# A change to a kernel

A Trainium2 kernel in raw Bass. Each change is traced through the code before it is run; then its result is given, and at the end why.

## The kernel

This version passes the check below. Parts that the changes do not touch are left out, as marked.

~~~python
import concourse.bass as bass
from concourse import mybir
from contextlib import ExitStack
P = 128
LOT = 3
WIN = 16
HALF = 64
LOTS = 11
GROUPS = ((0, 4), (4, 8), (8, 11))
NBANK = 6
NBANK1 = 3
SUB = 8
SPAN = 4
PAD_DST = 60000.0
class Dims:
    def __init__(self, n, e, d, rel):
        self.n, self.e, self.d, self.rel = n, e, d, rel
        self.nb = d // P
        self.cps = LOT * LOTS
        self.chunks = -(-e // P)
        self.segs = -(-self.chunks // self.cps)
        self.tiles = -(-(n + HALF) // P)
        self.kt = -(-(self.segs + 1) * LOTS // P)
        self.ncol = self.kt * P * LOT
# ... lines 25 to 30 stand in the diff
        return
    eng.wait_ge(sem, value)
def wait_alone(eng, sem, value, mark):
    eng.wait_ge(sem, value)
    eng.sem_inc(mark, 1)
def program(nc, x, src, dst, etype, w0, b0, w1, b1, out):
    f32, bf16, i32 = mybir.dt.float32, mybir.dt.bfloat16, mybir.dt.int32
    ALU, ACT, AX = mybir.AluOpType, mybir.ActivationFunctionType, mybir.AxisListType
    D = Dims(x.shape[0], src.shape[0], x.shape[1], w0.shape[0])
    N, E, DF, R, NB, KT, T = D.n, D.e, D.d, D.rel, D.nb, D.kt, D.tiles
    DF3 = 3 * DF
    LIM = 2 * P
    table0 = nc.dram_tensor("table0", (T * P, DF3), bf16).ap()
    table1 = nc.dram_tensor("table1", (T * P, DF3), bf16).ap()
    x1_d = nc.dram_tensor("x1_d", (T * P, DF), f32).ap()
    ends_d = nc.dram_tensor("ends_d", (2, D.ncol + SPAN), f32).ap()
    offs_d = nc.dram_tensor("offs_d", (KT, P), i32).ap()
    whole = ExitStack()
    with whole:
        def sb(name, shape, dt, ctx=whole):
            return ctx.enter_context(nc.sbuf_tensor(name, shape, dt))
        def sem(name, ctx=whole):
            return ctx.enter_context(nc.semaphore(name))
# ... lines 54 to 57 left out
        iota = sb("iota", [P, R * WIN], bf16)
        LE = LOT * P
        eps = sb("eps", [P, 1], f32)
# ... lines 61 to 63 left out
        arena = sb("arena", [P, max(WEND + D.ncol // 2, T * DF3 // 2)], f32)
        xres = arena[:, 0:T * DF].rearrange("p (t d) -> p t d", d=DF)
        w0t = arena[:, T * DF:WEND].rearrange("p (r b d) -> p r b d", r=R, b=NB)
        hs_all = arena[:, 0:T * DF3 // 2].bitcast(bf16).rearrange("p (t d) -> p t d", d=DF3)
# ... lines 68 to 76 left out
        ps_slot = whole.enter_context(nc.psum_tensor("ps_slot", [P, 6, 512], f32))
        ps_proj = whole.enter_context(nc.psum_tensor("ps_proj", [P, 512], f32))
        ps_aux = whole.enter_context(nc.psum_tensor("ps_aux", [P, 512], f32))
        with ExitStack() as pro:
            names = ("ld_e", "ld_x", "ld_w", "ld_c", "const", "memx", "edge", "etp", "ecp", "epse", "offw",
                     "offrd", "wtp", "wcp", "stat", "agg", "sd", "rstd", "nbias", "h32", "hi", "r1", "mid",
# ... lines 83 to 89 stand in the diff
            er = [sb(f"er{i}", [P, KT, LE], i32, pro) for i in range(3)]
            ef = [sb(f"ef{i}", [P, KT, LE], f32, pro) for i in range(4)]
            flat = [e[:, :, :].rearrange("p k j -> p (k j)") for e in er]
            inw, wid = ef[3], flat[1]
            dstT = flat[0].bitcast(f32)
            KC = KT * LOT
            ends = sb("ends", [P, 2, KC], f32, pro)
# ... lines 97 to 106 left out
            chunk_id = sb("chunk_id", [P, KT], i32, pro)
            seg_i = sb("seg_i", [P, KT], i32, pro)
            small = sb("small", [P, 6, KT], f32, pro)
            relT = sb("relT", [KT, P], i32, pro)
# ... lines 111 to 113 left out
            mv = sb("mv", [P, T, 2], f32, pro)
            rs = sb("rs", [P, T], f32, pro)
            nb = sb("nb", [P, T], f32, pro)
            h32 = sb("h32", [P, NH, DF], f32, pro)
            r1 = sb("r1", [P, NH, DF], f32, pro)
            hs = sb("hs", [P, NH, DF3], bf16, pro)
            full = E // (P * LE)
            rest_rows = (E - full * P * LE) // LE
            rest = E - full * P * LE - rest_rows * LE
            assert full == KT - 1
            n_edma = 2 + (1 if rest else 0)
            FULLT = (N - HALF) // P
            block = pro.enter_context(nc.Block())
            @block.sync
            def _(eng):
                wait(eng, S["padm"], 3)
                for a, r in zip((dst, src, etype), er):
                    eng.dma_start(r[:, 0:full, :], a[0:full * P * LE].rearrange("(k p j) -> p k j", p=P, j=LE)).then_inc(S["ld_e"], 16)
                    o = full * P * LE
                    eng.dma_start(r[0:rest_rows, full, :], a[o:o + rest_rows * LE].rearrange("(p j) -> p j", j=LE)).then_inc(S["ld_e"], 16)
                    if rest:
                        o += rest_rows * LE
                        eng.dma_start(r[rest_rows:rest_rows + 1, full, 0:rest], a[o:o + rest].rearrange("(p j) -> p j", p=1)).then_inc(S["ld_e"], 16)
                wait(eng, S["ends"], 1)
                wait(eng, S["padf"], 1)
                eng.dma_start(ends_d[:, D.ncol:D.ncol + SPAN], padf[:, :]).then_inc(S["endw"], 16)
                for i in range(2):
                    eng.dma_start(ends_d[i, 0:D.ncol].rearrange("(k p q) -> p k q", p=P, q=LOT),
                                  ends[:, i, :].rearrange("p (k q) -> p k q", q=LOT)).then_inc(S["endw"], 16)
                wait(eng, S["endw"], 48)
                for i, (r, o) in enumerate(((1, 0), (0, 1), (0, SPAN))):
                    eng.dma_start(near[:, i, :], ends_d[r, o:o + D.ncol].rearrange("(p c) -> p c", p=P)).then_inc(S["near"], 16)
                def window_starts():
                    wait(eng, S["rel"], 1)
                    eng.dma_start(offs_d, relT[:, :]).then_inc(S["offw"], 16)
                    wait(eng, S["offw"], 16)
                    row = offs_d.rearrange("(o k) p -> o (k p)", o=1)[:, 0:D.segs * LOTS].rearrange("o (s j) -> o s j", j=LOTS)
                    eng.dma_start(offr[:, :, 0:LOTS], row).then_inc(S["offrd"], 16)
                for t in range(T):
                    wait(eng, S["hi"], t + 1)
# ... lines 154 to 160 stand in the diff
                wait(eng, S["offrd"], 16)
                wait(eng, S["near"], 48)
            @block.scalar
            def _(eng):
                wait(eng, S["memx"], 2)
                eng.dma_start(xres[HALF:P, 0, :], x[0:HALF, :]).then_inc(s_x[0], 16)
                for li, (a, b) in enumerate(XL):
                    lo_t, hi_t = max(a, 1), min(b, FULLT + 1)
                    if hi_t > lo_t:
                        eng.dma_start(xres[:, lo_t:hi_t, :], x[lo_t * P - HALF:hi_t * P - HALF, :].rearrange("(t p) d -> p t d", p=P)).then_inc(s_x[li], 16)
                    if b == T:
                        eng.dma_start(xres[0:D.last_rows, T - 1, :], x[N - D.last_rows:N, :]).then_inc(s_x[li], 16)
                eng.dma_start(wld[:, :, :, :], w0.rearrange("r (b p) i -> p r b i", p=P)).then_inc(S["ld_w"], 16)
                eng.dma_start(w1s[:, :, :], w1.rearrange("(b p) o -> p b o", p=P)).then_inc(S["ld_c"], 16)
# ... lines 175 to 195 stand in the diff
                eng.memset(er[0][:, full, :], int(PAD_DST)).then_inc(S["padm"], 1)
                eng.memset(er[1][:, full, :], 0).then_inc(S["padm"], 1)
                eng.memset(er[2][:, full, :], 0).then_inc(S["padm"], 1)
                eng.memset(xres[:, 0, :], 0.0).then_inc(S["memx"], 1)
                eng.memset(xres[:, T - 1, :], 0.0).then_inc(S["memx"], 1)
                eng.iota(chunk_id[:, :], [[P, KT]], base=0, channel_multiplier=1).then_inc(S["const"], 1)
# ... lines 202 to 204 left out
                for m in (ident, identb):
                    eng.affine_select(out=m[:, :], in_=m[:, :], compare_op=ALU.not_equal, fill=1.0, base=0,
                                      pattern=[[-1, P]], channel_multiplier=1).then_inc(S["const"], 1)
                eng.iota(iota[:, :], [[1, R * WIN]], base=0, channel_multiplier=0,
                         allow_small_or_imprecise_dtypes=True).then_inc(S["const"], 1)
                eng.memset(ones[:, :], 1.0).then_inc(S["const"], 1)
                eng.memset(onef[:, :], 1.0).then_inc(S["const"], 1)
                eng.memset(onec[:, :], 1.0)
# ... lines 213 to 225 stand in the diff
                ne = [0]
                def step(ins):
# ... lines 228 to 255 stand in the diff
                        last = eng.bn_stats(st6[:, t, :], xres[:, t, :])
                    last.then_inc(S["stat"], 1)
                    wait(eng, S["stat"], li + 1)
# ... lines 259 to 265 stand in the diff
                    eng.scalar_tensor_tensor(nb[:, a:b], mv[:, a:b, 0], -1.0, rs[:, a:b], ALU.mult, ALU.mult).then_inc(S["nbias"], 1)
                copies = []
                for dest in (idxT[:, :], dstT, keyT[0], keyT[1]):
                    for k in range(KT):
                        d = dest[:, k * P * LOT:(k + 1) * P * LOT].rearrange("p (l q) -> p q l", q=LOT)
                        copies.append((d, ps_slot[:, len(copies) % 6, 0:LE].rearrange("p (q l) -> p q l", q=LOT)))
                copies.append((relT[:, :], ps_slot[0:KT, len(copies) % 6, 0:P]))
                for r in range(R):
                    copies.append((w0t[:, r, :, :].rearrange("p b o -> p (b o)"), ps_slot[:, len(copies) % 6, 0:NB * DF]))
                n_edge = len(copies) - R
                def copy(i):
                    wait(eng, S["etp"], i + 1)
                    ins = eng.tensor_copy(copies[i][0], copies[i][1])
                    ins.then_inc(S["ecp"], 1)
# ... lines 280 to 296 stand in the diff
                wait(eng, S["ecp"], 2 * KT)
                step(eng.tensor_scalar(wid, idxT[:, :], -(P - 1) / 2.0, 1.0 / P, ALU.add, ALU.mult))
                step(eng.scalar_tensor_tensor(klo[:, :], wid, -float(P), idxT[:, :], ALU.mult, ALU.add))
                step(eng.tensor_scalar(mkey[:, :], wid, float(SUB), None, ALU.mult))
                step(eng.tensor_scalar(wid, dstT, HALF - (SUB - 1) / 2.0, 1.0 / SUB, ALU.add, ALU.mult))
                step(eng.scalar_tensor_tensor(klo[:, :], wid, float(P), klo[:, :], ALU.mult, ALU.add))
                step(eng.scalar_tensor_tensor(mkey[:, :], wid, -float(SUB), mkey[:, :], ALU.mult, ALU.add))
                step(eng.scalar_tensor_tensor(mkey[:, :], dstT, float(HALF), mkey[:, :], ALU.add, ALU.add))
                wait(eng, S["wst"], 1)
                step(eng.tensor_copy(wst[:, :], wst_i[:, :]))
                for i in range(KC):
                    last = eng.tensor_scalar(below[:, i, :], wst[:, :], ends[:, 1, i:i + 1], None, ALU.is_gt)
                last.then_inc(S["below"], 1)
                step(eng.tensor_scalar(inw[:, :, :], ef[2][:, :, :], 0.0, None, ALU.is_ge))
                step(eng.scalar_tensor_tensor(inw[:, :, :], ef[2][:, :, :], float(WIN), inw[:, :, :], ALU.is_lt, ALU.mult))
                step(eng.tensor_reduce(nbad[:, 0:1], inw[:, :, :], AX.XY, ALU.add))
                wait(eng, S["near"], 48)
                step(eng.tensor_tensor(bad[:, 0, :], near[:, 1, :], near[:, 0, :], ALU.is_lt))
                step(eng.tensor_scalar(wi[:, :, :], near[:, 0::2, :], HALF - (SUB - 1) / 2.0, 1.0 / SUB, ALU.add, ALU.mult))
                step(eng.tensor_copy(wf[:, :, :], wi[:, :, :]))
                step(eng.tensor_tensor(bad[:, 1, :], wf[:, 1, :], wf[:, 0, :], ALU.is_le))
                step(eng.scalar_tensor_tensor(bad[:, 1, :], near[:, 2, :], PAD_DST, bad[:, 1, :], ALU.is_lt, ALU.mult))
                step(eng.tensor_tensor(bad[:, 2, :], ends[:, 1, :], ends[:, 0, :], ALU.is_le))
                step(eng.scalar_tensor_tensor(bad[:, 2, :], ends[:, 0, :], PAD_DST, bad[:, 2, :], ALU.is_lt, ALU.mult))
                step(eng.tensor_reduce(nbad[:, 1:2], bad[:, :, :], AX.XY, ALU.add))
                eng.tensor_tensor(cnt_in[:, :], nbad[:, 0:1], nbad[:, 1:2], ALU.subtract).then_inc(S["inw"], 1)
# ... lines 323 to 327 left out
            def _(eng):
                wait(eng, S["const"], 7)
                wait(eng, S["edge"], 1)
# ... lines 331 to 339 left out
                eng.transpose(ps_slot[0:KT, n % 6, 0:P], small[:, 2, :], ident[:, :]).then_inc(S["etp"], 1)
# ... lines 341 to 368 left out
def finishing(nc, D, layer, V, ctx, path):
# ... lines 370 to 372 left out
    R = D.rel if first else 1
    NB, DF, DF3, T = D.nb, D.d, 3 * D.d, D.tiles
    xres, ps_proj, dinv = V["xres"], V["ps_proj"], V["dinv"]
    def sb(name, shape, dt):
        return ctx.enter_context(nc.sbuf_tensor(f"{name}_{path}{layer}", shape, dt))
    def sem(name):
        return ctx.enter_context(nc.semaphore(f"{path}{layer}_{name}"))
    tile_in = sb("tile_in", [P, NB, R, P], f32)
    st6 = sb("st6", [P, 6], f32)
    mv = sb("mv", [P, 2], f32)
# ... lines 383 to 386 left out
    h32 = sb("h32", [P, DF], f32)
    r1 = sb("r1", [P, DF], f32) if first else None
    hs = sb("hs", [P, DF3], bf16) if first or path == "g" else None
# ... lines 390 to 396 left out
    E = {k: sem("e_" + k) for k in ("stat", "agg", "cnt", "v2", "sd", "r2", "a", "ab", "h32", "hi", "r1",
                                    "mid", "lo", "st", "y", "z", "o", "self_mm", "deg", "xin")}
    def tile_io(eng, t, n=None):
        n = t if n is None else n
        if first:
            wait(eng, E["hi"], n + 1)
            wait(eng, E["mid"], n + 1)
            wait_alone(eng, E["lo"], n + 1, s_mark[1])
            eng.dma_start(V["table1"][bass.ds(t * P, P), :], hs[:, :]).then_inc(E["st"], 16)
            eng.dma_start(V["x1_d"][bass.ds(t * P, P), :], x1[:, :]).then_inc(E["st"], 16)
            wait_alone(eng, E["st"], 32 * (n + 1), s_mark[1])
        else:
            eng.dma_start(x1[:, :], V["x1_d"][bass.ds(t * P, P), :]).then_inc(E["xin"], 16)
            wait_alone(eng, E["z"], n + 1, s_mark[1])
            if isinstance(t, int) and t == 0:
                eng.dma_start(V["out"][0:HALF, :], z[HALF:P, :]).then_inc(E["o"], 16)
            elif isinstance(t, int) and t == T - 1:
                eng.dma_start(V["out"][D.n - D.last_rows:D.n, :], z[0:D.last_rows, :]).then_inc(E["o"], 16)
            else:
                eng.dma_start(V["out"][bass.ds(t * P - HALF, P), :], z[:, :]).then_inc(E["o"], 16)
            wait(eng, E["xin"], 16 * (n + 1))
            wait_alone(eng, E["o"], 16 * (n + 1), s_mark[1])
    def finish_act(eng, t):
# ... lines 420 to 422 left out
        eng.activation(r2[:, :], v2[:, :], ACT.Sqrt).then_inc(E["sd"], 1)
        wait(eng, E["ab"], t + 1)
        eng.activation(h32[:, :], x1[:, :], ACT.Relu, scale=ab[:, 0:1], bias=ab[:, 1:2]).then_inc(E["h32"], 1)
        wait(eng, E["h32"], t + 1)
        wait(eng, E["st"], 32 * t)
        eng.activation(hs[:, 0:DF], h32[:, :], ACT.Copy).then_inc(E["hi"], 1)
        wait(eng, E["r1"], t + 1)
        eng.activation(hs[:, DF:2 * DF], r1[:, :], ACT.Copy).then_inc(E["mid"], 1)
    def finish_dve(eng, t, n=None):
        n = t if n is None else n
        if first:
            wait(eng, s_proj, n + 1)
            wait(eng, E["st"], 32 * t)
            eng.tensor_tensor(x1[:, :], ps_proj[:, 0:DF], xres[:, t, :], ALU.add).then_inc(s_x1, 1)
# ... lines 437 to 441 left out
            eng.bn_aggr(mv[:, :], st6[:, :]).then_inc(E["agg"], 1)
            wait(eng, E["agg"], t + 1)
            eng.tensor_scalar(v2[:, 0:1], mv[:, 1:2], 1e-5, None, ALU.add).then_inc(E["v2"], 1)
            wait(eng, E["sd"], t + 1)
# ... lines 446 to 448 left out
            eng.tensor_tensor(ab[:, 0:1], r2[:, 0:1], r2[:, 1:2], ALU.mult).then_inc(E["a"], 1)
            wait(eng, E["a"], t + 1)
            eng.scalar_tensor_tensor(ab[:, 1:2], mv[:, 0:1], -1.0, ab[:, 0:1], ALU.mult, ALU.mult).then_inc(E["ab"], 1)
            wait(eng, E["h32"], t + 1)
            wait(eng, E["hi"], t + 1)
            eng.tensor_tensor(r1[:, :], h32[:, :], hs[:, 0:DF], ALU.subtract).then_inc(E["r1"], 1)
            wait(eng, E["r1"], t + 1)
            wait(eng, E["mid"], t + 1)
            eng.tensor_tensor(hs[:, 2 * DF:DF3], r1[:, :], hs[:, DF:2 * DF], ALU.subtract).then_inc(E["lo"], 1)
# ... lines 458 to 460 left out
    def finish_steps(eng, t, n):
        def scale():
            wait(eng, s_proj, n + 1)
            eng.scalar_tensor_tensor(y[:, :], ps_proj[:, 0:DF], dinv[:, bass.ds(t, 1)], V["bias1"][:, :],
                                     ALU.mult, ALU.add).then_inc(s_x1, 1)
        def leaky():
            wait(eng, s_x1, n + 1)
            eng.scalar_tensor_tensor(h32[:, :], y[:, :], 0.2, y[:, :], ALU.mult, ALU.max).then_inc(E["y"], 1)
        def residual():
# ... lines 470 to 472 left out
            eng.tensor_tensor(z[:, :], h32[:, :], x1[:, :], ALU.add).then_inc(E["z"], 1)
        return [scale, leaky, residual]
    def project(eng, t, part, act_share=True):
# ... lines 476 to 494 left out
def aggregate_relations(nc, D, V):
    f32, bf16, i32 = mybir.dt.float32, mybir.dt.bfloat16, mybir.dt.int32
    ALU, ACT, AX = mybir.AluOpType, mybir.ActivationFunctionType, mybir.AxisListType
    layer = 0
    R = D.rel
    NQ = D.nb * R + 1
    AQ = R
    NB, DF, DF3, T, CPS, SEGS = D.nb, D.d, 3 * D.d, D.tiles, D.cps, D.segs
    W = R * WIN
    LIM = 2 * P
    AW = LIM + WIN
    idxT, key, offr, iota, ps_slot, ps_aux, dinv = (V[k] for k in ("idxT", "key", "offr", "iota", "ps_slot", "ps_aux", "dinv"))
    with ExitStack() as ctx:
        def sb(name, shape, dt):
            return ctx.enter_context(nc.sbuf_tensor(f"{name}_{layer}", shape, dt))
        def sem(name):
            return ctx.enter_context(nc.semaphore(f"s{layer}_{name}"))
        acc = sb("acc", [P, NQ, AW], f32)
        onehot = sb("onehot", [P, CPS, W], bf16)
        onedst = sb("onedst", [P, CPS, WIN], bf16)
        rows = sb("rows", [P, CPS, DF3], bf16)
        stage = sb("stage", [P, CPS], i32)
        scr = sb("scr", [P, P], f32)
        F = finishing(nc, D, layer, V, ctx, "s")
        tile_in, hs, E, s_proj, s_x1, s_cpv, s_cpa, s_mark = (
            F[k] for k in ("tile_in", "hs", "E", "s_proj", "s_x1", "s_cpv", "s_cpa", "s_mark"))
# ... lines 521 to 523 left out
        s_oh = sem("onehot")
        s_pe = sem("lot")
        s_acc = sem("acc")
        s_sha = sem("shift_act")
        s_shv = sem("shift_dve")
        s_tla = sem("tail_act")
# ... lines 530 to 535 stand in the diff
            return j - NBANK if j >= NBANK else max(k for k in range(LOTS) if k % NBANK == j) - LOTS
        block = ctx.enter_context(nc.Block())
        @block.gpsimd
        def _(eng):
            def body(s):
                for g in range(3):
                    wait_alone(eng, s_stage, s * 3 + g + 1, s_mark[0])
                    for c in chunks_of(g):
                        eng.indirect_dma_start(rows[:, c, :], None, V["table"],
                                               bass.IndirectOffsetOnAxis(ap=stage[:, c:c + 1], axis=0)).then_inc(s_rows[g], 16)
            body(0)
            body(1)
            with eng.Fori(2, SEGS) as s:
                body(s)
        @block.sync
        def _(eng):
            F["tile_io"](eng, 0)
# ... lines 553 to 559 stand in the diff
                wait(eng, s_pe, (s - 1) * LOTS + GROUPS[g][1])
                r = chunks_of(g)
                eng.activation(stage[:, r.start:r.stop], idxT[:, bass.ds(s * CPS + r.start, len(r))], ACT.Copy).then_inc(s_stage, 1)
            def boundary(s):
                wait(eng, s_acc, (s + 1) * LOTS)
                wait(eng, s_proj, s)
                eng.activation(tile_in[:, 0, :, :], acc[:, 0:AQ, 0:P], ACT.Copy).then_inc(s_cpa, 1)
                wait(eng, s_cpa, s + 1)
                eng.activation(acc[:, 0:AQ, 0:P], acc[:, 0:AQ, P:LIM], ACT.Copy).then_inc(s_sha, 1)
                wait(eng, s_sha, s + 1)
                eng.activation(acc[:, 0:AQ, P:P + WIN], acc[:, 0:AQ, LIM:AW], ACT.Copy).then_inc(s_tla, 1)
                wait(eng, s_tla, s + 1)
                eng.activation(acc[:, 0:AQ, P + WIN:AW], V["ident"][:, 0:1].unsqueeze(1).to_broadcast([P, R, P]), ACT.Copy,
                               scale=0.0).then_inc(s_bnd, 1)
# ... lines 574 to 589 left out
        def _(eng):
            def build_onehot(s, g):
                wait(eng, s_pe, (s - 1) * LOTS + GROUPS[g][1])
# ... lines 593 to 604 left out
            def accumulate(s, g, off):
                for j in range(*GROUPS[g]):
# ... lines 607 to 610 left out
                    part = ps_slot[:, j % NBANK, 0:NQ * WIN].rearrange("p (q w) -> p q w", w=WIN)
                    eng.tensor_tensor(win, part, win, ALU.add).then_inc(s_acc, 1)
            def boundary(s, shift=True):
                wait(eng, s_acc, (s + 1) * LOTS if shift else SEGS * LOTS)
                wait(eng, s_proj, s)
                own = slice(AQ if shift else 0, NQ)
                eng.tensor_tensor(scr[:, :], acc[:, NQ - 1, 0:P], V["ident"][:, :], ALU.mult).then_inc(E["cnt"], 1)
# ... lines 618 to 620 left out
                eng.tensor_reduce(dinv[:, bass.ds(s, 1)], scr[:, :], AX.X, ALU.add).then_inc(E["deg"], 1)
                if shift:
                    wait(eng, s_cpv, s + 1)
                    eng.tensor_copy(acc[:, own, 0:P], acc[:, own, P:LIM]).then_inc(s_shv, 1)
                    wait(eng, s_shv, s + 1)
                    eng.tensor_copy(acc[:, own, P:P + WIN], acc[:, own, LIM:AW]).then_inc(s_tlv, 1)
                    wait(eng, s_tlv, s + 1)
                    eng.memset(acc[:, own, P + WIN:AW], 0.0).then_inc(s_bndv, 1)
            def body(s):
# ... lines 630 to 637 left out
                boundary(s)
                if not (isinstance(s, int) and s == 0):
                    F["finish_dve"](eng, s - 1)
            eng.memset(acc[:, :, :], 0.0).then_inc(s_zero, 1)
            build_onehot(0, 0)
            body(0)
# ... lines 644 to 653 stand in the diff
            def group(s, g):
                wait(eng, s_rows[g], (s + 1) * (16 * len(chunks_of(g))))
                wait(eng, s_oh, s * 3 + g + 1)
                for j in range(*GROUPS[g]):
                    wait(eng, s_acc, s * LOTS + last_use(j) + 1)
                    o = ps_slot[:, j % NBANK, :]
                    lot = range(j * LOT, (j + 1) * LOT)
# ... lines 661 to 665 left out
                    for c in lot:
                        last = eng.matmul(o[:, NB * W:NB * W + WIN], V["ones"][:, :], onedst[:, c, :],
# ... lines 668 to 681 left out
def aggregate_mixed(nc, D, V):
    f32, bf16, f16, i32 = mybir.dt.float32, mybir.dt.bfloat16, mybir.dt.float16, mybir.dt.int32
    ALU, ACT = mybir.AluOpType, mybir.ActivationFunctionType
    NB, DF, DF3, T, CPS, TG = D.nb, D.d, 3 * D.d, D.tiles, D.cps, D.tg
    assert D.td == TG and TG >= 4
    LIM = 2 * P
    AW = LIM + WIN
# ... lines 689 to 692 left out
    idxT, key, offr, iota, ps_slot, ps_aux, hs_all = (
        V[k] for k in ("idxT", "key", "offr", "iota", "ps_slot", "ps_aux", "hs_all"))
    with ExitStack() as ctx:
        def sb(name, shape, dt):
            return ctx.enter_context(nc.sbuf_tensor(f"{name}_1", shape, dt))
        def sem(name):
            return ctx.enter_context(nc.semaphore(f"s1_{name}"))
        acc = sb("acc", [P, NB, AW], f32)
        onehot = sb("onehot", [P, CPS, WIN], bf16)
        rows = sb("rows", [P, CPS, DF3], bf16)
# ... lines 703 to 706 left out
        hot_m = sb("hot_m", [P, 2, SPAN, MW], bf16)
        counts = [sb(f"counts{i}", [P, T, P], bf16) for i in range(2)]
        lo_key = sb("lo_key", [P, 2, SPAN], f32)
        dsum = sb("dsum", [P, DF], f32)
        F = finishing(nc, D, 1, V, ctx, "s")
# ... lines 712 to 718 stand in the diff
        s_pe = sem("lot")
        s_acc = sem("acc")
        s_shv = sem("shift_dve")
        s_tlv = sem("tail_dve")
        s_bndv = sem("boundary_dve")
# ... lines 724 to 730 left out
        def chunks_of(g):
            return range(LOT * GROUPS[g][0], LOT * GROUPS[g][1])
        def last_use(j):
            return j - NBANK1 if j >= NBANK1 else max(k for k in range(LOTS) if k % NBANK1 == j) - LOTS
        def at_least(s, k):
            return not isinstance(s, int) or s >= k
# ... lines 737 to 741 left out
                body(s, 0)
                body(s + 1, 1)
            if (TG - 2) % 2:
                body(TG - 1, (TG - 1) % 2)
        def gathered(s):
# ... lines 747 to 753 stand in the diff
        LAST = T // 8
        SHARE = [w * (T - LAST) // NW for w in range(NW)] + [T]
        block = ctx.enter_context(nc.Block())
        @block.gpsimd
        def _(eng):
            eng.iota(iota_m[:, :], [[1, MW]], base=0, channel_multiplier=0,
                     allow_small_or_imprecise_dtypes=True).then_inc(s_iota, 1)
            eng.iota(kk[:, :], [[P, D.nsub]], base=TG * NW * P, channel_multiplier=0,
                     allow_small_or_imprecise_dtypes=True).then_inc(s_iota, 1)
            def body(s, _):
                for g in range(3):
                    wait_alone(eng, s_stage, s * 3 + g + 1, s_mark[0])
                    for c in chunks_of(g):
                        eng.indirect_dma_start(rows[:, c, :], None, V["table"],
                                               bass.IndirectOffsetOnAxis(ap=stage[:, c:c + 1], axis=0)).then_inc(s_rows[g], 16)
            steps(body, eng)
# ... lines 770 to 776 stand in the diff
                F["tile_io"](eng, *dense(s))
            F["tile_io"](eng, *gathered(TG))
            F["tile_io"](eng, *dense(TG))
            F["tile_io"](eng, *dense(TG + 1))
        @block.scalar
        def _(eng):
            def put_stage(s, g):
                wait(eng, s_pe, (s - 1) * LOTS + GROUPS[g][1])
                r = chunks_of(g)
                eng.activation(stage[:, r.start:r.stop], idxT[:, bass.ds(s * CPS + r.start, len(r))], ACT.Copy).then_inc(s_stage, 1)
            def copy_sum(s):
                wait(eng, s_sum, s - 1)
                wait(eng, s_dt, s - 1)
                eng.activation(dsum[:, :], ps_slot[:, SUM_BANK, 0:DF], ACT.Copy).then_inc(s_ds, 1)
            def take_dense(s):
# ... lines 792 to 794 left out
                eng.activation(tile_in[:, :, 0, :], ps_aux[:, 0:NB * P].rearrange("p (b w) -> p b w", b=NB), ACT.Copy).then_inc(s_cpv, 1)
            def body(s, buf):
                if at_least(s, 2):
                    copy_sum(s)
                for w in range(NW):
# ... lines 800 to 802 left out
                    eng.activation(counts[buf][:, :, w * SUB:(w + 1) * SUB],
                                   ps_slot[:, COUNT_BANKS[w % 2], 0:MW].rearrange("p (t d) -> p t d", d=SUB), ACT.Copy).then_inc(s_ev, 1)
                    if w in ENDS:
                        put_stage(s + 1, ENDS[w])
                    if w == 2 and at_least(s, 2):
# ... lines 808 to 815 left out
        def _(eng):
            def build_onehot(s, g):
                wait(eng, s_pe, (s - 1) * LOTS + GROUPS[g][1])
                r = chunks_of(g)
                k = key[:, bass.ds(s * CPS + r.start, len(r))]
                eng.tensor_tensor(onehot[:, r.start:r.stop, :], iota[:, 0:WIN].unsqueeze(1).to_broadcast([P, len(r), WIN]),
                                  k.unsqueeze(2).to_broadcast([P, len(r), WIN]), ALU.is_equal).then_inc(s_oh, 1)
# ... lines 823 to 825 left out
            def accumulate(s, j, off):
# ... lines 827 to 831 left out
                eng.tensor_tensor(win, part, win, ALU.add).then_inc(s_acc, 1)
            def build_hot(s, w, first_chunk):
                wait(eng, s_cnt, s * NW + w - 1)
                eng.tensor_scalar(lo_key[:, w % 2, :], V["klo"][:, bass.ds(first_chunk, SPAN)], kk[:, bass.ds(s * NW + w, 1)], None,
                                  ALU.subtract).then_inc(s_lo, 1)
# ... lines 837 to 839 left out
                eng.tensor_tensor(hot_lo[:, w % 2, :, :], iota[:, :].unsqueeze(1).to_broadcast([P, SPAN, P]),
                                  lo_key[:, w % 2, :].unsqueeze(2).to_broadcast([P, SPAN, P]), ALU.is_equal).then_inc(s_hot, 1)
            def boundary(s, n):
                wait(eng, s_acc, (s + 1) * LOTS)
                wait(eng, s_proj, n)
                wait(eng, E["self_mm"], s + 1)
                eng.tensor_tensor(tile_in[:, :, 0, :], acc[:, :, 0:P],
                                  ps_aux[:, 0:NB * P].rearrange("p (b w) -> p b w", b=NB), ALU.add).then_inc(s_cpv, 1)
                wait(eng, s_cpv, n + 1)
                eng.tensor_copy(acc[:, :, 0:P], acc[:, :, P:LIM]).then_inc(s_shv, 1)
                wait(eng, s_shv, s + 1)
                eng.tensor_copy(acc[:, :, P:P + WIN], acc[:, :, LIM:AW]).then_inc(s_tlv, 1)
                wait(eng, s_tlv, s + 1)
                eng.memset(acc[:, :, P + WIN:AW], 0.0).then_inc(s_bndv, 1)
            def body(s, _):
                off = values(offr[0:1, s, 0:LOTS], LIM, "the window starts are clamped to 0..LIM when they are computed")
                finish = (F["finish_steps"](eng, *gathered(s)) if at_least(s, 1) else []) + (
                    F["finish_steps"](eng, *dense(s)) if at_least(s, 2) else [])
                for w in range(NW):
                    if w % 8 == 0:
                        firsts = values(V["subr"][0:1, s, w:w + 8], D.chunks, "they count chunks")
# ... lines 861 to 865 left out
                    if 0 <= j < LOTS:
# ... lines 867 to 872 left out
                boundary(s, 2 * s - 1 if at_least(s, 1) else 0)
# ... lines 874 to 876 left out
            build_onehot(0, 0)
            steps(body, eng)
            F["finish_dve"](eng, *gathered(TG))
            for s in (TG, TG + 1):
                F["finish_dve"](eng, *dense(s))
# ... lines 882 to 890 stand in the diff
                        last = eng.matmul(ps_aux[:, b * P:(b + 1) * P], hs_all[:, s, p * DF + b * P:p * DF + (b + 1) * P],
                                          V["identb"][:, :], start=(p == 0), stop=(p == 2))
                last.then_inc(E["self_mm"], 1)
            def sum_lot(s, j):
                g = GROUP_OF[j]
# ... lines 896 to 898 left out
                wait(eng, s_acc, s * LOTS + last_use(j) + 1)
                o = ps_slot[:, j % NBANK1, :]
                lot = range(j * LOT, (j + 1) * LOT)
                for b in range(NB):
                    for c in lot:
                        for p in range(3):
                            last = eng.matmul(o[:, b * WIN:(b + 1) * WIN], rows[:, c, p * DF + b * P:p * DF + (b + 1) * P],
                                              onehot[:, c, :], start=(c == lot[0] and p == 0), stop=(c == lot[-1] and p == 2))
                last.then_inc(s_pe, 1)
            def count(s, w):
                wait(eng, s_hot, s * NW + w + 1)
                wait(eng, s_ev, s * NW + w - 1)
                for j in range(SPAN):
                    last = eng.matmul(ps_slot[:, COUNT_BANKS[w % 2], 0:MW], hot_lo[:, w % 2, j, :], hot_m[:, w % 2, j, :],
                                      start=(j == 0), stop=(j == SPAN - 1))
# ... lines 914 to 919 stand in the diff
                for t in range(SHARE[w], SHARE[w + 1]):
                    for p in range(3):
                        eng.matmul(o, counts[1 - buf][:, t, :], hs_all[:, t, p * DF:(p + 1) * DF], start=(t == 0 and p == 0), stop=False)
                if w == NW - 1:
                    for p in range(3):
                        last = eng.matmul(o, V["identb"][:, :], hs_all[:, TG + s - 1, p * DF:(p + 1) * DF], start=False, stop=(p == 2))
# ... lines 926 to 929 left out
            def transpose_sum(s):
                wait(eng, s_ds, s - 1)
                wait(eng, s_cpv, dense(s)[1])
                for b in range(NB):
                    last = eng.transpose(ps_aux[:, b * P:(b + 1) * P], dsum[:, b * P:(b + 1) * P], V["ident"][:, :])
                last.then_inc(s_dt, 1)
            def body(s, buf):
                for w in range(NW):
                    count(s, w)
                    if w == 0 and at_least(s, 1):
                        project(gathered(s)[1])
                    if w == 1 and at_least(s, 2):
                        transpose_sum(s)
                    if 0 <= w - LOT_AT < LOTS:
                        sum_lot(s, w - LOT_AT)
                    if at_least(s, 1):
                        multiply(s, buf, w)
                    if w == 4 and at_least(s, 2):
# ... lines 948 to 959 left out
def aggregate_any(nc, D, layer, V):
    f32, bf16, i32 = mybir.dt.float32, mybir.dt.bfloat16, mybir.dt.int32
    ALU, AX = mybir.AluOpType, mybir.AxisListType
    first = layer == 0
    R = D.rel if first else 1
    NB, DF, DF3, T, E_, CH = D.nb, D.d, 3 * D.d, D.tiles, D.e, D.chunks
# ... lines 966 to 972 left out
    with ExitStack() as ctx:
        def sb(name, shape, dt):
            return ctx.enter_context(nc.sbuf_tensor(f"{name}_a{layer}", shape, dt))
        def sem(name):
            return ctx.enter_context(nc.semaphore(f"a{layer}_{name}"))
        F = finishing(nc, D, layer, V, ctx, "g")
        tile_in, hs, E = F["tile_in"], F["hs"], F["E"]
# ... lines 980 to 990 left out
        s_c = sem("const")
        s_ch = sem("chain")
        s_pad, s_zero, s_copy = sem("pad"), sem("zero"), sem("copy")
# ... lines 994 to 997 left out
        def chunks(body, eng):
# ... lines 999 to 1001 left out
        def tiles(body, eng):
# ... lines 1003 to 1006 left out
        with nc.Block() as block:
            @block.gpsimd
            def _(eng):
# ... lines 1010 to 1015 left out
                def body(c):
                    wait_alone(eng, s_idx, c + 1, F["s_mark"][0])
                    eng.indirect_dma_start(grow[:, :], None, V["table"], bass.IndirectOffsetOnAxis(ap=idx[:, 0:1], axis=0)).then_inc(s_row, 16)
# ... lines 1019 to 1029 left out
            def _(eng):
# ... lines 1031 to 1039 left out
                def body(c):
# ... lines 1041 to 1043 left out
                    for a, row, col in ((dst_p, drow, dcol), (typ_p, trow, tcol)):
                        part = a[bass.ds(c * P, P)]
                        eng.dma_start(row[:, :], part.rearrange("(o p) -> o p", o=1).to_broadcast([P, P])).then_inc(s_ld, 16)
# ... lines 1047 to 1050 left out
            def _(eng):
                n = [0]
                def step(ins, at=0):
                    n[0] += 1
                    ins.then_inc(s_ch, 1)
                    wait(eng, s_ch, at + n[0])
# ... lines 1057 to 1064 left out
                def body(c):
# ... lines 1066 to 1068 left out
                    eng.tensor_scalar(idx[:, :], idxT[:, bass.ds(c, 1)], 1.0, None, ALU.mult).then_inc(s_idx, 1)
# ... lines 1070 to 1076 left out
                    eng.tensor_scalar(kidx[:, :], kcol[:, :], float(HALF * R), None, ALU.add).then_inc(s_kidx, 1)
# ... lines 1078 to 1090 left out
                    eng.tensor_tensor(old[:, :], ps_aux[:, 0:SW], old[:, :], ALU.add).then_inc(s_new, 1)
                chunks(body, eng)
            @block.tensor
            def _(eng):
# ... lines 1095 to 1098 left out
        with nc.Block() as block:
            @block.sync
            def _(eng):
                def body(t):
# ... lines 1103 to 1105 left out
                    if not first:
                        eng.dma_start(hs[:, :], V["table"][bass.ds(t * P, P), :]).then_inc(s_self, 16)
# ... lines 1108 to 1113 left out
            def _(eng):
# ... lines 1115 to 1124 left out
            def _(eng):
                tiles(lambda t: F["finish_act"](eng, t), eng)
            @block.vector
            def _(eng):
                eng.sem_inc(s_free, 1)
                def body(t):
                    wait(eng, s_big, 16 * (t + 1))
                    if first:
                        eng.tensor_reduce(dinv[:, bass.ds(t, 1)], big[:, :, DF], AX.X, ALU.add).then_inc(E["deg"], 1)
                        eng.sem_inc(s_new, 1)
                    else:
                        wait(eng, s_self, 16 * (t + 1))
                        eng.tensor_tensor(selff[:, :], hs[:, 0:DF], hs[:, DF:2 * DF], ALU.add).then_inc(E["cnt"], 1)
                        wait(eng, E["cnt"], t + 1)
                        eng.tensor_tensor(selff[:, :], selff[:, :], hs[:, 2 * DF:DF3], ALU.add).then_inc(E["stat"], 1)
                        wait(eng, E["stat"], t + 1)
                        eng.tensor_tensor(big[:, 0, 0:DF], big[:, 0, 0:DF], selff[:, :], ALU.add).then_inc(s_new, 1)
# ... lines 1142 to 1169 left out
~~~

## The check

Each version is built for the chip and then run in the instruction-level simulator with its race detector on. The run must end, and the outputs must be finite and agree with the reference within bounds. A version can fail by a data race, a semaphore race, a deadlock, NaN or inf, wrong values, a read of memory that it has not written, or a refusal by the build. The simulator fills memory that was never written with NaN and refuses most reads of bytes that still belong to an earlier tile.

## Change 1, to the kernel above

~~~diff
--- before.py
+++ after.py
@@ -25,6 +25,7 @@
         self.tg = self.tiles // 2
         self.td = self.tiles - self.tg
         self.nsub = self.td * P // SUB
+        self.early = (self.tiles - 1) * 2 // 3
         self.last_rows = n - (P * (self.tiles - 1) - HALF)
 def wait(eng, sem, value):
     if isinstance(value, int) and value <= 0:
@@ -83,7 +84,7 @@
                      "lo", "padm", "rel", "cnst0", "inw", "cntp", "cnt", "ends", "endw",
                      "near", "bad", "wst", "below", "subp", "subc", "padf")
             S = {k: sem("p_" + k) for k in names}
-            NH = 4
+            NH = 6
             XL = [(a, min(a + 6, T)) for a in range(0, T, 6)]
             s_t0 = [sem(f"p_t0_{i}") for i in range(NH)]
             s_x = [sem(f"p_x_{i}") for i in range(len(XL))]
@@ -154,7 +155,7 @@
                     wait(eng, S["mid"], t + 1)
                     wait(eng, S["lo"], t + 1)
                     eng.dma_start(table0[t * P:(t + 1) * P, :], hs[:, t % NH, :]).then_inc(s_t0[t % NH], 16)
-                    if t == min(4 * KT + NH + 1, T - 1):
+                    if t == T // 2:
                         window_starts()
                 for k in range(NH):
                     wait(eng, s_t0[k], 16 * ((T - k + NH - 1) // NH))
@@ -175,21 +176,28 @@
                 eng.dma_start(bias0[:, :], b0.rearrange("(o d) -> o d", o=1)).then_inc(S["ld_c"], 16)
                 eng.dma_start(bias1[:, :], b1.rearrange("(o d) -> o d", o=1).to_broadcast([P, DF])).then_inc(S["ld_c"], 16)
                 wait(eng, S["const"], 7)
-                for li, (a, b) in enumerate(XL):
-                    wait(eng, S["agg"], li + 1)
-                    eng.activation(rs[:, a:b], mv[:, a:b, 1], ACT.Sqrt, bias=eps[:, :]).then_inc(S["sd"], 1)
-                for t in range(T):
-                    li = t // 6
-                    k = t % NH
-                    wait(eng, S["nbias"], li + 1)
-                    wait(eng, S["lo"], t - NH + 1)
-                    eng.activation(h32[:, k, :], xres[:, t, :], ACT.Relu, scale=rs[:, t:t + 1], bias=nb[:, t:t + 1]).then_inc(S["h32"], 1)
-                    if t >= NH:
-                        wait(eng, s_t0[k], 16 * (t // NH))
-                    wait(eng, S["h32"], t + 1)
-                    eng.activation(hs[:, k, 0:DF], h32[:, k, :], ACT.Copy).then_inc(S["hi"], 1)
+                def second(t):
                     wait(eng, S["r1"], t + 1)
-                    eng.activation(hs[:, k, DF:2 * DF], r1[:, k, :], ACT.Copy).then_inc(S["mid"], 1)
+                    eng.activation(hs[:, t % NH, DF:2 * DF], r1[:, t % NH, :], ACT.Copy).then_inc(S["mid"], 1)
+                for li in range(len(XL) + 1):
+                    if li < len(XL):
+                        a, b = XL[li]
+                        wait(eng, S["agg"], li + 1)
+                        eng.activation(rs[:, a:b], mv[:, a:b, 1], ACT.Sqrt, bias=eps[:, :]).then_inc(S["sd"], 1)
+                    if li == 0:
+                        continue
+                    wait(eng, S["nbias"], li)
+                    for t in range(*XL[li - 1]):
+                        k = t % NH
+                        wait(eng, S["lo"], t - NH + 1)
+                        eng.activation(h32[:, k, :], xres[:, t, :], ACT.Relu, scale=rs[:, t:t + 1], bias=nb[:, t:t + 1]).then_inc(S["h32"], 1)
+                        if t >= NH:
+                            wait(eng, s_t0[k], 16 * (t // NH))
+                        if t > 0:
+                            second(t - 1)
+                        wait(eng, S["h32"], t + 1)
+                        eng.activation(hs[:, k, 0:DF], h32[:, k, :], ACT.Copy).then_inc(S["hi"], 1)
+                second(T - 1)
                 wait(eng, S["ld_c"], 48)
             @block.gpsimd
             def _(eng):
@@ -213,13 +221,17 @@
                 eng.memset(eps[:, :], 1e-5).then_inc(S["const"], 1)
                 eng.memset(padf[:, :], PAD_DST).then_inc(S["padf"], 1)
                 eng.iota(wst_i[:, :], [[SUB, D.nsub]], base=D.tg * P - HALF, channel_multiplier=0).then_inc(S["wst"], 1)
+                def third(t):
+                    k = t % NH
+                    wait(eng, S["mid"], t + 1)
+                    eng.tensor_tensor(hs[:, k, 2 * DF:DF3], r1[:, k, :], hs[:, k, DF:2 * DF], ALU.subtract).then_inc(S["lo"], 1)
                 for t in range(T):
                     k = t % NH
-                    wait(eng, S["r1"], t + 1)
-                    wait(eng, S["mid"], t + 1)
-                    if t >= NH:
-                        wait(eng, s_t0[k], 16 * (t // NH))
-                    eng.tensor_tensor(hs[:, k, 2 * DF:DF3], r1[:, k, :], hs[:, k, DF:2 * DF], ALU.subtract).then_inc(S["lo"], 1)
+                    wait(eng, S["hi"], t + 1)
+                    eng.tensor_tensor(r1[:, k, :], h32[:, k, :], hs[:, k, 0:DF], ALU.subtract).then_inc(S["r1"], 1)
+                    if t > 0:
+                        third(t - 1)
+                third(T - 1)
             @block.vector
             def _(eng):
                 seg_f, base, rel, orig = (small[:, i, :] for i in range(4))
@@ -228,28 +240,30 @@
                     ne[0] += 1
                     ins.then_inc(S["epse"], 1)
                     wait(eng, S["epse"], ne[0])
-                wait(eng, S["const"], 1)
-                mid_c = float((LOTS - 1) // 2)
-                step(eng.tensor_scalar(seg_f, chunk_id[:, :], -mid_c, 1.0 / LOTS, ALU.add, ALU.mult))
-                step(eng.tensor_copy(seg_i[:, :], seg_f))
-                step(eng.tensor_copy(orig, seg_i[:, :]))
-                step(eng.tensor_scalar(orig, orig, float(P), float(-HALF), ALU.mult, ALU.add))
-                wait(eng, S["ld_e"], 16 * 3 * n_edma)
-                step(eng.tensor_copy(ef[3][:, :, :], er[0][:, :, :]))
-                chunks = ef[3][:, :, :].rearrange("p k (q j) -> p (k q) j", q=LOT)
-                step(eng.tensor_reduce(ends[:, 0, :], chunks, AX.X, ALU.min))
-                eng.tensor_reduce(ends[:, 1, :], chunks, AX.X, ALU.max).then_inc(S["ends"], 1)
-                wait(eng, S["ends"], 1)
-                step(eng.tensor_reduce(base, ends[:, 0, :].rearrange("p (k q) -> p k q", q=LOT), AX.X, ALU.min))
-                step(eng.tensor_tensor(rel, base, orig, ALU.subtract))
-                step(eng.tensor_scalar(rel, rel, 0.0, float(LIM), ALU.max, ALU.min))
-                step(eng.tensor_tensor(base, rel, orig, ALU.add))
-                bc = small[:, 1, :].unsqueeze(2).to_broadcast([P, KT, LE])
-                step(eng.tensor_tensor(ef[2][:, :, :], ef[3][:, :, :], bc, ALU.subtract))
-                step(eng.tensor_scalar(ef[1][:, :, :], er[2][:, :, :], float(WIN), None, ALU.mult))
-                step(eng.tensor_tensor(ef[1][:, :, :], ef[1][:, :, :], ef[2][:, :, :], ALU.add))
-                eng.tensor_scalar(ef[0][:, :, :], er[1][:, :, :], float(HALF), None, ALU.add).then_inc(S["edge"], 1)
-                for li, (a, b) in enumerate(XL):
+                def edge_keys():
+                    wait(eng, S["const"], 1)
+                    mid_c = float((LOTS - 1) // 2)
+                    step(eng.tensor_scalar(seg_f, chunk_id[:, :], -mid_c, 1.0 / LOTS, ALU.add, ALU.mult))
+                    step(eng.tensor_copy(seg_i[:, :], seg_f))
+                    step(eng.tensor_copy(orig, seg_i[:, :]))
+                    step(eng.tensor_scalar(orig, orig, float(P), float(-HALF), ALU.mult, ALU.add))
+                    wait(eng, S["ld_e"], 16 * 3 * n_edma)
+                    step(eng.tensor_copy(ef[3][:, :, :], er[0][:, :, :]))
+                    chunks = ef[3][:, :, :].rearrange("p k (q j) -> p (k q) j", q=LOT)
+                    step(eng.tensor_reduce(ends[:, 0, :], chunks, AX.X, ALU.min))
+                    eng.tensor_reduce(ends[:, 1, :], chunks, AX.X, ALU.max).then_inc(S["ends"], 1)
+                    wait(eng, S["ends"], 1)
+                    step(eng.tensor_reduce(base, ends[:, 0, :].rearrange("p (k q) -> p k q", q=LOT), AX.X, ALU.min))
+                    step(eng.tensor_tensor(rel, base, orig, ALU.subtract))
+                    step(eng.tensor_scalar(rel, rel, 0.0, float(LIM), ALU.max, ALU.min))
+                    step(eng.tensor_tensor(base, rel, orig, ALU.add))
+                    bc = small[:, 1, :].unsqueeze(2).to_broadcast([P, KT, LE])
+                    step(eng.tensor_tensor(ef[2][:, :, :], ef[3][:, :, :], bc, ALU.subtract))
+                    step(eng.tensor_scalar(ef[1][:, :, :], er[2][:, :, :], float(WIN), None, ALU.mult))
+                    step(eng.tensor_tensor(ef[1][:, :, :], ef[1][:, :, :], ef[2][:, :, :], ALU.add))
+                    eng.tensor_scalar(ef[0][:, :, :], er[1][:, :, :], float(HALF), None, ALU.add).then_inc(S["edge"], 1)
+                def stats(li):
+                    a, b = XL[li]
                     n_x = (a == 0) + (min(b, FULLT + 1) > max(a, 1)) + (b == T)
                     wait(eng, s_x[li], 16 * n_x)
                     for t in range(a, b):
@@ -259,7 +273,8 @@
                     for t in range(a, b):
                         last = eng.bn_aggr(mv[:, t, :], st6[:, t, :])
                     last.then_inc(S["agg"], 1)
-                for li, (a, b) in enumerate(XL):
+                def scales(li):
+                    a, b = XL[li]
                     wait(eng, S["sd"], li + 1)
                     eng.reciprocal(rs[:, a:b], rs[:, a:b]).then_inc(S["rstd"], 1)
                     wait(eng, S["rstd"], li + 1)
@@ -280,17 +295,19 @@
                     if i == n_edge - 1:
                         wait(eng, S["ecp"], i + 1)
                         eng.memset(small[:, 5, 0:1], 0.0).then_inc(S["rel"], 1)
+                EARLY = min(2, len(XL) - 1)
                 done = 0
-                for t in range(T):
-                    k = t % NH
-                    wait(eng, S["h32"], t + 1)
-                    wait(eng, S["hi"], t + 1)
-                    if t >= NH:
-                        wait(eng, S["mid"], t - NH + 1)
-                    eng.tensor_tensor(r1[:, k, :], h32[:, k, :], hs[:, k, 0:DF], ALU.subtract).then_inc(S["r1"], 1)
-                    if done < len(copies):
-                        copy(done)
-                        done += 1
+                for li in range(len(XL)):
+                    if li == EARLY:
+                        edge_keys()
+                    stats(li)
+                    if li > 0:
+                        scales(li - 1)
+                    for _ in range(3 if li > EARLY else 0):
+                        if done < len(copies):
+                            copy(done)
+                            done += 1
+                scales(len(XL) - 1)
                 while done < len(copies):
                     copy(done)
                     done += 1
@@ -530,6 +547,7 @@
         s_tlv = sem("tail_dve")
         s_bnd = sem("boundary")
         s_bndv = sem("boundary_dve")
+        s_early = sem("early")
         def chunks_of(g):
             return range(LOT * GROUPS[g][0], LOT * GROUPS[g][1])
         def last_use(j):
@@ -553,7 +571,11 @@
             with eng.Fori(2, SEGS) as s:
                 F["tile_io"](eng, s - 1)
             F["tile_io"](eng, T - 2)
+            for a in range(0, D.early, 8):
+                b = min(a + 8, D.early)
+                eng.dma_start(V["hs_all"][:, a:b, :], V["table1"][a * P:b * P, :].rearrange("(t p) d -> p t d", p=P)).then_inc(s_early, 16)
             F["tile_io"](eng, T - 1)
+            wait(eng, s_early, 16 * -(-D.early // 8))
         @block.scalar
         def _(eng):
             def put_stage(s, g):
@@ -644,10 +666,10 @@
             body(1)
             with eng.Fori(2, SEGS) as s:
                 body(s)
-            F["finish_dve"](eng, T - 2)
             wait(eng, s_bnd, SEGS)
             wait(eng, s_bndv, SEGS)
             boundary(T - 1, shift=False)
+            F["finish_dve"](eng, T - 2)
             F["finish_dve"](eng, T - 1)
         @block.tensor
         def _(eng):
@@ -712,7 +734,7 @@
         tile_in, E, s_proj, s_cpv, s_mark = (F[k] for k in ("tile_in", "E", "s_proj", "s_cpv", "s_mark"))
         s_zero = sem("zero")
         s_iota = sem("iota")
-        s_all = [sem("all0"), sem("all")]
+        s_all = sem("all")
         s_stage = sem("stage")
         s_rows = [sem(f"rows{g}") for g in range(3)]
         s_oh = sem("onehot")
@@ -747,7 +769,7 @@
             return s - 1, (2 * s - 3 if at_least(s, 2) else 0)
         def dense(s):
             return TG + s - 2, (2 * TG - 1 if isinstance(s, int) and s > TG else 2 * s - 2)
-        ALL = [(a, min(a + 10, T)) for a in range(0, T, 10)]
+        ALL = [(a, min(a + 6, T)) for a in range(D.early, T, 6)]
         LOT_AT = NW - 2 - LOTS
         GROUP_OF = {j: g for g in range(3) for j in range(*GROUPS[g])}
         ENDS = {GROUPS[g][1] - 1 + LOT_AT: g for g in range(3)}
@@ -770,7 +792,7 @@
         @block.sync
         def _(eng):
             for a, b in ALL:
-                eng.dma_start(hs_all[:, a:b, :], V["table"][a * P:b * P, :].rearrange("(t p) d -> p t d", p=P)).then_inc(s_all[min(a, 1)], 16)
+                eng.dma_start(hs_all[:, a:b, :], V["table"][a * P:b * P, :].rearrange("(t p) d -> p t d", p=P)).then_inc(s_all, 16)
             F["tile_io"](eng, 0, 0)
             with eng.Fori(2, TG) as s:
                 F["tile_io"](eng, *gathered(s))
@@ -882,9 +904,6 @@
         @block.tensor
         def _(eng):
             def self_rows(s, buf):
-                if not at_least(s, 1):
-                    wait(eng, s_all[0], 16)
-                    wait(eng, s_all[1], 16 * (len(ALL) - 1))
                 wait(eng, s_cpv, (2 * s - 1) if at_least(s, 2) else s)
                 for b in range(NB):
                     for p in range(3):
@@ -914,6 +933,8 @@
                 last.then_inc(s_cnt, 1)
             def multiply(s, buf, w):
                 if w == 0:
+                    if not at_least(s, 2):
+                        wait(eng, s_all, 16 * len(ALL))
                     wait(eng, s_ev, s * NW)
                     wait(eng, s_ds, s - 1)
                 o = ps_slot[:, SUM_BANK, 0:DF]
~~~

### Trace

1. The hunks, in order.
- `Dims.early = (tiles - 1) * 2 // 3`: a new tile count.
- `NH` 4 to 6: slots of `h32`, `r1`, `hs`, and the `s_t0` list.
- Sync: `window_starts()` moves to `t == T // 2`.
- ACT prologue: one loop over `XL` mixes `Sqrt` batches with tile work. `second(t-1)` lags one tile.
- Pool: computes `r1` and the third part. The `s_t0` wait goes.
- DVE: `edge_keys`, `stats`, `scales` become functions. The `r1` loop is gone and three copies follow each batch after `EARLY`.
- Layer 0: `s_early`, and loads of `hs_all[:, 0:early]` from `table1` on sync.
- Layer 0 DVE: `finish_dve(T-2)` moves after `boundary(T-1, shift=False)`.
- Layer 1: one `s_all`, `ALL` starts at `D.early`, and the wait moves from `self_rows` to `multiply`.

2. Sizes. The inputs are not printed, so they must be bounded. `tile_io` covers 0, then 1 to SEGS-2, then T-2 and T-1, so SEGS = T-1. `assert D.td == TG` needs T even. `assert full == KT - 1` also binds. Example: n=4000, e=128000 gives T = ceil(4064/128) = 32, chunks 1000, segs 31, KT = ceil(352/128) = 3 and full = 128000 // 49152 = 2. All hold. By contrast n=3000, e=96000 gives T=24, KT=3, full=1 and fails the assertion; n=4096 gives T=33, odd. T=32 is the natural candidate and is used below; the dependence on T is checked in step 7.

3. Prologue slots. Can `r1[k]` be overwritten too early? Pool at tile t waits `S["hi"]` t+1 and rewrites the slot last used by tile t-6. `third(t-6)` was issued on Pool after `S["mid"]` t-5, so ACT's read is over. Pool itself read that slot with the same partitions, and `hi(t)` on ACT follows its wait `S["lo"] >= t-5`, which is `third(t-6)` complete. `third(t-1)` reads `r1` that Pool wrote: its `mid` wait implies ACT saw `S["r1"] >= t`. Closed.

4. Dropped `s_t0` wait on Pool. `third(t)` writes `hs[k, 2DF:]`. ACT waits `s_t0[k] >= 16*(t//6)` before `hi(t)`, and Pool passed `hi` t+1. The old store's read is therefore complete. `h32[k]` is read by Pool for r1 of t-6, which finishes before `lo` t-5; ACT waits for that. The operands are SBUF only, legal for Pool.

5. Is the lagged ACT order circular with Pool? ACT at t waits `lo` t-5, then the store, then `second(t-1)` waits `r1` t. Pool's `r1(t-1)` needs only `hi` t, already issued. `third(t-1)` comes after `r1(t)`, which needs `hi(t)`; ACT issues `hi(t)` after `second(t-1)`. No cycle between those two.

6. Can the moved `window_starts()` cycle with the new DVE order? Sync at t=16 issues the store of tile 16, then does `wait(eng, S["rel"], 1)`. `rel` is raised only by `if i == n_edge - 1:` in DVE's `copy`. The list has 4*KT + 1 = 13 edge copies, so `rel` needs copy 12.
DVE trips, `EARLY` = 2, `len(XL)` = 6:
- li=0: stats(0).
- li=1: stats(1), scales(0).
- li=2: edge_keys, stats(2), scales(1), no copies.
- li=3: stats(3), scales(2), copies 0-2.
- li=4: stats(4), scales(3), copies 3-5.
- li=5: stats(5), scales(4), copies 6-8.
- After the loop: `scales(len(XL) - 1)`, and only then copies 9-12.
`scales(5)` does `wait(eng, S["sd"], 6)`.
ACT trips:
- li=3: Sqrt(3), tiles 12-17.
- li=4: Sqrt(4), so sd = 5, then tiles 18-23.
- li=5: Sqrt(5), so sd = 6.
Sixth `sd` therefore needs tile 23 issued. Tile 22 has slot 4 and waits `s_t0[4] >= 48`: stores of 4, 10, 16, all issued. Tile 23 has slot 5 and waits `s_t0[5] >= 16 * (23 // 6) = 48`: stores of 5, 11, 17. Store 17 stands behind `window_starts()` on sync.
The cycle: ACT tile 23 waits for store 17; sync waits for `rel`; DVE reaches copy 12 only after `scales(5)`; `scales(5)` waits for Sqrt(5), behind tile 23 on ACT. It depends on no timing. The old code issued every Sqrt before any tile, so it had no such edge.

7. How does this vary with T? Work before the final `scales` reaches tile 6*(len(XL)-2) - 1, and the store block allows tiles up to T/2 + 6. T=30: len 5, tile 17 against 21, no cycle. T=28: the same. T=32: 23 against 22, cycle. T=40: KT=4, 17 edge copies, len 7, in-loop copies 12, tile 29 against 26, cycle. So smaller even T escape and T=32 is the first to be caught. `T = 32` agrees with the round input pair of step 2, but the inputs themselves are unseen.

8. Remaining places: `hs_all` early. It overlays `arena`, 1.5*DF floats per tile against `xres` at DF. early = 31*2//3 = 20 gives 30*DF floats, below tile 31's start at 31*DF, and `finish_dve(T-1)` reads only tile 31. `w0t` starts at 32*DF. Tiles 0 to 30 of `xres` are read before `lo` T-1, which `tile_io(T-2)` waits for. Its `wait_alone(eng, E["st"], 32 * (n + 1), ...)` also lands the table rows, matching the Trainium skill's DMA page, where the full completion count means landed data. Three DMAs, waited at 48 before the block ends. Closed.

9. DVE tail of layer 0. `boundary(31)` waits `s_proj` 31, i.e. project(30), whose PSUM predecessor `finish_dve(29)` was issued in body(30). The loop already has `boundary(s)` before `finish_dve(s-1)`. The inside of `project` is left out; the printed lines show no cycle.

10. Layer 1. `ALL` = (20,26), (26,32). `self_rows` reads tile s, at most 15, below 20, loaded in layer 0. `multiply` first runs at s=1, w=0, where `not at_least(s, 2)` holds, and waits 32 on `s_all`. Closed. The selection between paths is left out.

11. Space: six slots add 2048 + 2048 + 3072 bytes per partition for DF=256 (if NB is 2). The total cannot be formed.

12. Weighing: every buffer check closes. The one fault is step 6, certain on every schedule once T is 32 or more, absent at T of 30 or less. The likely shape is T=32, so the forecast is a run that stops in the prologue, with ACT, sync and DVE waiting on each other.

Verdict before the run: it deadlocks (chance of passing: 25 in 100).

### Result

The version deadlocked.

~~~text
DeadlockException: Deadlock detected!
simulate(): machine quiescent with 64 timeline(s) still parked — deadlock:
  core 0 I-1102: parked on SemWait { wait: SyncWait { sync_type: semaphore, id: 116, ant_name: Some("p_sd"), wait_mode: sem_ge_imm, wait_value: Some(8), wait_reg: None }, receive_overhead_ns: 7 }
  core 0 I-1282: parked on SemWait { wait: SyncWait { sync_type: semaphore, id: 108, ant_name: Some("p_ecp"), wait_mode: sem_ge_imm, wait_value: Some(16), wait_reg: None }, receive_overhead_ns: 29 }
[cut]
~~~

## Trying a fix

Step 6 found this cycle. The `p_sd` wait for 8 is `scales(7)`, parked behind ACT's eighth Sqrt; the `p_ecp` wait for 16 fits the fifteen copies DVE made in trips 3 to 7. The message is cut. The `rel` wait must stand behind every store that the last Sqrt needs.

~~~diff
--- before.py
+++ after.py
@@ -156,5 +156,5 @@
                     wait(eng, S["lo"], t + 1)
                     eng.dma_start(table0[t * P:(t + 1) * P, :], hs[:, t % NH, :]).then_inc(s_t0[t % NH], 16)
-                    if t == T // 2:
+                    if t == max(T // 2, T - 2 * NH):
                         window_starts()
                 for k in range(NH):
~~~

The last Sqrt follows tiles up to 6*(len(XL)-2)-1, at most T-8, which need stores up to T-14. Sync now issues stores through at least T-12 before waiting for `rel`, so DVE can finish `scales` and the edge copies. No buffer or semaphore is added. The window rows arrive later, but sync still waits for `offrd`. The main risk is a fault in layer 0 or 1 that the stopped prologue hid, or in left-out lines. Chance of passing: 82 in 100.

The patched version passed the check.

The pass confirms that the later call opens the ring; the patched version was not run on a chip. It cures the fault and keeps the call inside the store loop, but places it behind more stores: the call moves from `t == T // 2` to T-12. No run tested the other hunks alone. "The `rel` wait must stand behind every store that the last Sqrt needs" is too strong: making the edge copies before DVE waits for the first Sqrt that needs a store held back behind the `rel` wait would also do.

## Why change 1 failed

Each engine's block meets its waits in program order, as the code writes them. A wait placed between two stores therefore holds back every later store, and what raises its semaphore must not need one of those.

Before the change two things protected the lines: every Sqrt was issued before any tile, and DVE made one copy per tile, so copy 4*KT came at tile 4*KT, ahead of the call at `4 * KT + NH + 1`.

The Trainium skill's page on debugging hangs lists unsatisfiable semaphore waits as a hang cause, so a chip would hang too (not run).

The trace in hindsight. The forecast of a deadlock was right, and step 6 decided it.

Step 12, "certain on every schedule once T is 32 or more", is false. At T = 34 and 36, `len(XL)` is 6, the last tile before the final Sqrt is 23, and the stores allow tiles up to 23 and 24, so neither closes the ring. T = 38 does: 29 against 25.

Step 12's "The likely shape is T=32" is false too. There DVE would stop waiting for `p_sd` at 6, while the message shows 8. That wait leaves ACT stopped among tiles 30 to 35; the blocked tile is T/2 + 7, so T is even and from 46 to 56. Step 8's "Three DMAs" rested on the same guess: these sizes give four or five early loads. The pass of the patched version shows no fault in what steps 8 to 10 closed, but tests none of it alone.

To carry over. When a blocking wait is moved within a store loop, or the work of another engine is reordered around it, check that what raises the awaited semaphore does not need, through slot-reuse waits on any engine, a store that stands behind the wait. Check this for each tile count the sizes allow: T = 32 and T = 34 have the same number of batches, and only T = 32 closes the ring.
